# A change to a kernel

A Trainium2 kernel in Tile for eight cores. Each change is traced through the code before it is run; then its result is given, and at the end why.

## The inputs

From the reference program:

~~~python
kernel_name = 'mk_prb_d1_jaxref_r8_8d8976'
~~~

The reference program's inputs, by name, type and shape, before any split over the cores:

~~~text
L0_attn_x: bfloat16 [16, 256, 128]
L0_attn_Wq: bfloat16 [1024, 128]
L0_attn_Wk: bfloat16 [1024, 128]
L0_attn_Wv: bfloat16 [1024, 128]
L0_attn_Wa: bfloat16 [1024, 128]
L0_attn_ba: bfloat16 [1024]
L0_attn_Wb: bfloat16 [16, 128]
L0_attn_bb: bfloat16 [16]
L0_attn_Wg: bfloat16 [16, 128]
L0_attn_bg: bfloat16 [16]
L0_attn_WaR: bfloat16 [1024, 128]
L0_attn_baR: bfloat16 [1024]
L0_attn_Wo: bfloat16 [128, 1024]
L0_attn_ln_w: bfloat16 [128]
L0_attn_ln_b: bfloat16 [128]
L0_ffn_w1_w: bfloat16 [512, 128]
L0_ffn_w1_s: bfloat16 [512]
L0_ffn_w2_w: bfloat16 [512, 128]
L0_ffn_w2_s: bfloat16 [512]
L0_ffn_h1_w: bfloat16 [512, 512]
L0_ffn_h1_s: bfloat16 [512]
L0_ffn_h2_w: bfloat16 [512, 512]
L0_ffn_h2_s: bfloat16 [512]
L0_ffn_w3_w: bfloat16 [128, 512]
L0_ffn_w3_s: bfloat16 [128]
~~~

## The kernel

This version passes the check below.

~~~python
import numpy as np
import ml_dtypes
from contextlib import ExitStack
from concourse import mybir
ACT = mybir.ActivationFunctionType
ALU = mybir.AluOpType
BF = mybir.dt.bfloat16
F32 = mybir.dt.float32
LA_MAX = 220.0
def input_shard_spec():
    return {"L0_attn_x": (("core_a", "core_b", "hbm"), None, None)}
def _consts():
    i = np.arange(128)
    blk = i // 32
    same = (blk[:, None] == blk[None, :])
    tri = same * ((i[:, None] <= i[None, :]).astype(np.float32) - (i[:, None] % 32 <= 15).astype(np.float32))
    mid = ((blk[:, None] == np.arange(4)[None, :]) & (i[:, None] % 32 <= 15)).astype(np.float32)
    mid = np.concatenate([mid, np.zeros((128, 4), np.float32)], 1)
    s = (i % 32)[:, None]
    t = np.arange(32)[None, :]
    d = -(s < t).astype(np.float32)
    p = (s < t).astype(np.float32)
    q = (s <= t).astype(np.float32)
    i32 = (s == t).astype(np.float32)
    seln = np.zeros((128, 8, 32), np.float32)
    selb = np.zeros((128, 8, 128), np.float32)
    tcol = np.zeros((128, 4), np.float32)
    for hp in range(8):
        for par in range(2):
            seln[64 * par:64 * par + 64, hp, 2 * hp + par] = 1.0
            for ty in range(3):
                selb[32 * ty + 2 * hp + par, hp, 64 * par:64 * par + 64] = 1.0
    for ty, val in ((0, -0.5), (1, -1.0), (2, -1.0)):
        tcol[32 * ty:32 * ty + 32, ty] = val
    parts = [("ident", np.eye(128, dtype=np.float32)), ("tcol", tcol), ("trin", -tri), ("tria", tri), ("mid", mid),
             ("m96", np.concatenate([d, p, q], 1)), ("m64", np.concatenate([d, q], 1)), ("i32", i32),
             ("seln", seln.reshape(128, -1)), ("selb", selb.reshape(128, -1))]
    off, o = {}, 0
    for n, a in parts:
        off[n] = (o, o + a.shape[1])
        o += a.shape[1]
    return np.concatenate([a for _, a in parts], 1), off
def kernel(tc, ins, outs):
    nc = tc.nc
    V, S, G, T = nc.vector, nc.scalar, nc.gpsimd, nc.tensor
    I = {k[3:]: v for k, v in ins.items()}
    out = outs[0]
    with ExitStack() as es:
        c1 = es.enter_context(tc.sbuf_pool(name="c1", bufs=1))
        w2 = es.enter_context(tc.sbuf_pool(name="w2", bufs=2))
        wc = es.enter_context(tc.sbuf_pool(name="wc", bufs=2))
        pg = es.enter_context(tc.psum_pool(name="pg", bufs=6))
        p2 = es.enter_context(tc.psum_pool(name="p2", bufs=1))
        def ps(dt=F32):
            return pg.tile([128, 512 if dt == F32 else 1024], dt, name="ps", tag="ps")
        def mm(o, l, r, start=True, stop=True):
            return T.matmul(o, l, r, start=start, stop=stop, skip_group_check=True)
        def act(o, i, f, **kw):
            return S.activation(o, i, f, **kw)
        def cp(eng, o, i):
            if eng is S:
                S.copy(o, i)
            else:
                V.tensor_copy(out=o, in_=i)
        def tt(o, a, b, op, eng=V):
            eng.tensor_tensor(out=o, in0=a, in1=b, op=op)
        S.preload_act_table_set("natural_log_exp_and_others")
        xt = c1.tile([128, 4, 128], BF, name="xt")
        for hf in range(2):
            nc.sync.dma_start(out=xt[:, 2 * hf:2 * hf + 2, :], in_=I["attn_x"][:, hf * 128:(hf + 1) * 128, :].rearrange("b t d -> t b d"))
        carr, off = _consts()
        ct = nc.inline_tensor(carr.astype(ml_dtypes.bfloat16), name="kconsts")
        cst = c1.tile([128, carr.shape[1]], BF, name="cst")
        nsm = off["trin"][0]
        nc.sync.dma_start(out=cst[:, :nsm], in_=ct[:, :nsm])
        wn = {}
        def wload(n, tg, j, eng):
            if (tg, "t") not in wn:
                wn[tg, "t"] = w2.tile([128, 2, 8, 128], BF, name="n" + tg, tag=tg, bufs=1)
            eng.dma_start(out=wn[tg, "t"][:, j], in_=I["attn_" + n][:, :].rearrange("(r p) d -> p r d", p=128))
            wn[n] = wn[tg, "t"][:, j]
        wload("Wk", "kb", 0, nc.sync)
        wload("Wa", "qb", 0, nc.sync)
        nc.sync.dma_start(out=cst[:, nsm:], in_=ct[:, nsm:])
        barow = c1.tile([128, 2, 1024], BF, name="barow")
        ones = c1.tile([128, 128], BF, name="ones")
        bgb = c1.tile([128, 1], BF, name="bgb")
        bgn = c1.tile([32, 128], BF, name="bgn")
        V.memset(bgb[:], 0.0)
        V.memset(ones[:], 1.0)
        V.memset(barow[:], 0.0)
        lnwb = c1.tile([128, 2], BF, name="lnwb")
        G.dma_start(out=lnwb[:, 0:1], in_=I["attn_ln_w"][:].rearrange("(p o) -> p o", o=1))
        G.dma_start(out=lnwb[:, 1:2], in_=I["attn_ln_b"][:].rearrange("(p o) -> p o", o=1))
        G.dma_start(out=barow[0:1, 0, :], in_=I["attn_ba"][:].rearrange("(o p) -> o p", o=1))
        G.dma_start(out=bgb[32:48, :], in_=I["attn_bb"][:].rearrange("(p o) -> p o", o=1))
        G.dma_start(out=bgb[64:80, :], in_=I["attn_bg"][:].rearrange("(p o) -> p o", o=1))
        G.dma_start(out=bgn[0:16, :], in_=I["attn_Wb"][:, :])
        G.dma_start(out=bgn[16:32, :], in_=I["attn_Wg"][:, :])
        G.dma_start(out=barow[0:1, 1, :], in_=I["attn_baR"][:].rearrange("(o p) -> o p", o=1))
        wload("WaR", "qb", 1, G)
        wload("Wq", "kb", 1, G)
        wload("Wv", "tmp", 0, G)
        G.dma_start(out=wn["tmp", "t"][:, 1], in_=I["attn_Wo"][:, :].rearrange("p (r d) -> p r d", r=8))
        wn["Wo"] = wn["tmp", "t"][:, 1]
        def C(n):
            return cst[:, off[n][0]:off[n][1]]
        ident, trin, tria = C("ident"), C("trin"), C("tria")
        midm = C("mid")[:, 0:4]
        m96, m64, i32 = C("m96"), C("m64"), C("i32")
        seln = C("seln").rearrange("p (h m) -> p h m", h=8)
        def bc(m, n):
            return m.unsqueeze(1).to_broadcast([128, n, m.shape[1]])
        epst = c1.tile([128, 1], F32, name="epst")
        V.memset(epst[:], 1e-5)
        st = c1.tile([128, 4, 6], F32, name="st")
        mv = c1.tile([128, 4, 2], F32, name="mv")
        for k in range(4):
            V.bn_stats(out=st[:, k, :], in_=xt[:, k, :])
            V.bn_aggr(out=mv[:, k, :], in_=st[:, k, :])
        rs = c1.tile([128, 4, 4], F32, name="rs")
        act(rs[:, :, 0], mv[:, :, 1], ACT.Ln, bias=epst[:])
        act(rs[:, :, 0], rs[:, :, 0], ACT.Exp, scale=-0.5)
        tt(rs[:, :, 1], rs[:, :, 0], rs[:, :, 0], ALU.mult)
        tt(rs[:, :, 1], rs[:, :, 1], mv[:, :, 1], ALU.mult)
        act(rs[:, :, 2], rs[:, :, 1], ACT.Ln, bias=epst[:])
        act(rs[:, :, 2], rs[:, :, 2], ACT.Exp, scale=-0.5)
        tt(rs[:, :, 3], rs[:, :, 2], rs[:, :, 0], ALU.mult)
        xn2 = c1.tile([128, 4, 128], BF, name="xn2")
        for k in range(4):
            V.tensor_scalar(out=xn2[:, k, :], in0=xt[:, k, :], scalar1=mv[:, k, 0:1], scalar2=rs[:, k, 3:4], op0=ALU.subtract, op1=ALU.mult)
        lnf = c1.tile([128, 2], F32, name="lnf")
        V.tensor_copy(out=lnf[:], in_=lnwb[:])
        xn2T = c1.tile([128, 512], BF, name="xn2T")
        p_ = ps(BF)
        for k in range(4):
            T.transpose(p_[:, k * 128:(k + 1) * 128], xn2[:, k, :], ident)
        V.tensor_scalar(out=xn2T[:], in0=p_[:, 0:512], scalar1=lnf[:, 0:1], scalar2=lnf[:, 1:2], op0=ALU.mult, op1=ALU.add)
        nbg = c1.tile([128, 1], F32, name="nbg")
        lnbias = c1.tile([128, 1], F32, name="lnbias")
        V.memset(lnbias[0:32, :], 0.0)
        V.memset(lnbias[32:64, :], 1.0)
        V.memset(lnbias[64:128, :], 1.0)
        bgT = c1.tile([128, 2, 32], BF, name="bgT")
        V.memset(bgT[:], 0.0)
        def trans(dst, blocks, eng):
            p_ = ps(BF)
            for i, bl in enumerate(blocks):
                T.transpose(p_[:, i * 128:(i + 1) * 128], bl, ident)
            cp(eng, dst, p_[:, 0:128 * len(blocks)])
        WT = {}
        def wtrans(n, eng):
            WT[n] = c1.tile([128, 1024], BF, name="T" + n)
            trans(WT[n][:], [wn[n][:, r, :] for r in range(8)], eng)
        wtrans("Wk", S)
        wtrans("Wa", V)
        selb = w2.tile([128, 3, 1024], BF, name="selb", tag="selb", bufs=1)
        tcf = c1.tile([128, 4], F32, name="tcf")
        V.tensor_copy(out=tcf[:], in_=C("tcol"))
        for ty in range(3):
            G.tensor_scalar(out=selb[:, ty, :], in0=C("selb"), scalar1=tcf[:, ty:ty + 1], scalar2=None, op0=ALU.mult)
        wtrans("WaR", S)
        p_ = ps(BF)
        T.transpose(p_[:, 0:32], bgn[:], ident[0:32, 0:32])
        V.tensor_copy(out=bgT[:, :, 0:16], in_=p_[:, 0:32].rearrange("p (t h) -> p t h", t=2))
        V.tensor_scalar(out=nbg[:], in0=bgb[:], scalar1=-1.0, scalar2=None, op0=ALU.mult)
        Vt, Us, Ur, Ss, Sr, oT = {}, {}, {}, {}, {}, {}
        fsc = c1.tile([128, 2, 8, 2, 8], F32, name="fsc")
        H = [dict(), dict()]
        def alloc(hf):
            d = H[hf]
            d["KPQ"] = w2.tile([128, 8, 8, 96], BF, name="KPQ", tag="KPQ")
            d["KQR"] = w2.tile([128, 8, 8, 64], BF, name="KQR", tag="KQR")
            d["KnT"] = [w2.tile([128, 8, 4, 2, 32], BF, name=f"KnT{s}", tag=f"KnT{s}") for s in range(2)]
            d["Gpq"] = w2.tile([128, 32, 96], BF, name="Gpq", tag="Gpq")
            d["Gqr"] = w2.tile([128, 32, 64], BF, name="Gqr", tag="Gqr")
            d["MT"] = [w2.tile([128, 32, 32], BF, name=f"MT{s}", tag=f"MT{s}") for s in range(2)]
        def phaseA(hf):
            d = H[hf]
            alloc(hf)
            n0 = hf * 256
            xs = xn2T[:, n0:n0 + 256]
            kb = w2.tile([128, 8, 256], BF, name="kb", tag="kb", bufs=1)
            qb = w2.tile([128, 8, 256], BF, name="qb", tag="qb", bufs=1)
            sp = w2.tile([128, 2, 2, 1024], BF, name="sp", tag="sp", bufs=1)
            def proj(dst, W, eng):
                for h2 in range(4):
                    p_ = ps()
                    for j in range(2):
                        mm(p_[:, j * 256:(j + 1) * 256], WT[W][:, (2 * h2 + j) * 128:(2 * h2 + j + 1) * 128], xs)
                    cp(eng, dst[:, 2 * h2:2 * h2 + 2, :], p_[:].rearrange("p (j n) -> p j n", j=2))
                    yield
            def alpha(si, W):
                for b in range(2):
                    ea = sp[:, si, b, :]
                    for j in range(2):
                        p_ = ps()
                        mm(p_[:], ones[:], barow[:, si, j * 512:(j + 1) * 512], start=True, stop=False)
                        mm(p_[:], xn2T[:, n0 + b * 128:n0 + (b + 1) * 128], WT[W][:, j * 512:(j + 1) * 512], start=False, stop=True)
                        act(sp[:, si, b, j * 512:(j + 1) * 512], p_[:], ACT.Exp, scale=-1.0)
                        yield
                    V.tensor_scalar(out=ea, in0=ea, scalar1=LA_MAX, scalar2=None, op0=ALU.min)
                    act(ea, ea, ACT.Ln, bias=1.0)
            yield from proj(kb, "Wk", V)
            yield from alpha(0, "Wa")
            k2 = w2.tile([128, 8, 256], BF, name="k2", tag="tmp", bufs=1)
            tt(k2[:], kb[:], kb[:], ALU.mult)
            p_ = ps()
            mm(p_[32:64, 0:256], bgT[:, 0, :], xs)
            mm(p_[64:96, 0:256], bgT[:, 1, :], xs)
            for hp in range(8):
                mm(p_[0:32, 0:256], seln[:, hp, :], k2[:, hp, :], start=hp == 0, stop=hp == 7)
            E = w2.tile([96, 256], F32, name="E", tag="E", bufs=1)
            act(E[32:64, :], p_[32:64, 0:256], ACT.Exp, scale=-1.0, bias=nbg[32:64, :])
            act(E[64:96, :], p_[64:96, 0:256], ACT.Exp, scale=-1.0, bias=nbg[64:96, :])
            V.tensor_scalar(out=E[0:32, :], in0=p_[0:32, 0:256], scalar1=1e-24, scalar2=None, op0=ALU.max)
            V.tensor_scalar(out=E[:], in0=E[:], scalar1=1e30, scalar2=None, op0=ALU.min)
            F = w2.tile([96, 256], F32, name="F", tag="F", bufs=1)
            act(F[:], E[:], ACT.Ln, bias=lnbias[0:96, :])
            Fh = w2.tile([96, 256], BF, name="Fh", tag="Fh", bufs=1)
            Fl = w2.tile([96, 256], BF, name="Fl", tag="Fl", bufs=1)
            V.tensor_copy(out=Fh[:], in_=F[:])
            tt(Fl[:], F[:], Fh[:], ALU.subtract)
            yield
            if hf == 0:
                wtrans("Wq", V)
                wtrans("Wv", V)
                wtrans("Wo", S)
                yield
            yield from alpha(1, "WaR")
            rnb = w2.tile([128, 8, 256], BF, name="rnb", tag="tmp", bufs=1)
            def sb(ty, hp):
                return selb[0:96, ty, hp * 128:(hp + 1) * 128]
            for h2 in range(4):
                p_ = ps()
                for j in range(2):
                    mm(p_[:, j * 256:(j + 1) * 256], sb(0, 2 * h2 + j), Fh[:], start=True, stop=False)
                    mm(p_[:, j * 256:(j + 1) * 256], sb(0, 2 * h2 + j), Fl[:], start=False, stop=True)
                act(rnb[:, 2 * h2:2 * h2 + 2, :], p_[:].rearrange("p (j n) -> p j n", j=2), ACT.Exp)
                yield
            kh = kb
            tt(kh[:], kb[:], rnb[:], ALU.mult)
            yield from proj(qb, "Wq", V)
            AA = w2.tile([128, 2, 8, 8, 34], BF, name="AA", tag="AA", bufs=1)
            Ai = w2.tile([128, 2, 2, 8, 128], BF, name="Ai", tag="Ai", bufs=1)
            d["Kn"] = Kn = [Ai[:, s] for s in range(2)]
            KPQ, KQR = d["KPQ"], d["KQR"]
            pm = ps()
            pmv = pm[:, 0:128].rearrange("p (s h j) -> p s h j", s=2, h=8)
            for si in range(2):
                for hp in range(8):
                    for b in range(2):
                        mm(pmv[:, si, hp, b * 4:(b + 1) * 4], sp[:, si, b, hp * 128:(hp + 1) * 128], midm)
            RN = w2.tile([128, 2, 8, 2, 4], F32, name="RN", tag="RN")
            d["RN"] = RN
            act(AA[:, :, :, :, 1], pmv, ACT.Exp)
            act(RN[:].rearrange("p s h b c -> p s h (b c)"), pmv, ACT.Exp, scale=-1.0)
            yield
            kx = [None, None]
            for g in range(2):
                hs = slice(4 * g, 4 * g + 4)
                for hp in range(4 * g, 4 * g + 4):
                    pd = ps()
                    pdv = pd[:].rearrange("p (s n) -> p s n", s=2)
                    for si in range(2):
                        for b in range(2):
                            mm(pdv[:, si, b * 128:(b + 1) * 128], sp[:, si, b, hp * 128:(hp + 1) * 128], trin)
                    act(AA[:, :, hp, :, 2:34], pdv.rearrange("p s (j t) -> p s j t", j=8), ACT.Exp)
                    yield
                    pn = ps()
                    pnv = pn[:].rearrange("p (s n) -> p s n", s=2)
                    for si in range(2):
                        mm(pnv[:, si, :], sb(1 + si, hp), Fh[:], start=si == 0, stop=False)
                    for si in range(2):
                        for b in range(2):
                            mm(pnv[:, si, b * 128:(b + 1) * 128], sp[:, si, b, hp * 128:(hp + 1) * 128], tria, start=False, stop=True)
                    act(Ai[:, :, :, hp, :], pnv.rearrange("p s (b n) -> p s b n", b=2), ACT.Exp)
                    yield
                khv = kh[:, hs, :].rearrange("p h (j t) -> p h j t", j=8)
                qv = qb[:, hs, :].rearrange("p h (j t) -> p h j t", j=8)
                def av(si, o):
                    return AA[:, si, hs, :, o:o + 32]
                tt(KPQ[:, hs, :, 0:32], khv, av(0, 2), ALU.mult)
                for si in range(2):
                    for b in range(2):
                        tt(Kn[si][:, b, hs], kh[:, hs, b * 128:(b + 1) * 128], Kn[si][:, b, hs], ALU.mult)
                    if si == 0:
                        tt(KQR[:, hs, :, 0:32], khv, av(1, 2), ALU.mult)
                tt(KPQ[:, hs, :, 32:64], khv, av(0, 1), ALU.mult, G)
                tt(KPQ[:, hs, :, 64:96], qv, av(0, 2), ALU.mult, V if g else G)
                tt(KQR[:, hs, :, 32:64], qv, av(1, 2), ALU.mult, V if g == 0 else G)
                d["ready", g] = True
                yield
            fv = fsc[:, :, :, :, 4 * hf:4 * hf + 4]
            for si in range(2):
                A33 = AA[:, si].rearrange("p h (b c) x -> p h b c x", b=2)
                tt(fv[:, si, :, :, 0:3], A33[:, :, :, 0:3, 33], RN[:, si, :, :, 1:4], ALU.mult)
                if hf == 0:
                    V.tensor_copy(out=fsc[:, si, :, :, 3], in_=A33[:, :, :, 3, 33])
            Vn = w2.tile([128, 2, 2, 512], BF, name="Vn", tag="sp", bufs=1)
            wv = WT["Wv"][:].rearrange("k (h p i) -> k h p i", h=8, p=2)
            for b in range(2):
                for p in range(2):
                    p_ = ps()
                    mm(p_[:].rearrange("p (h i) -> p h i", h=8), xn2T[:, n0 + b * 128:n0 + b * 128 + 128], wv[:, :, p, :])
                    cp(V if p else S, Vn[:, b, p, :], p_[:])
                yield
            for cc in range(4):
                v_ = Vt[4 * hf + cc] = wc.tile([128, 512], BF, name="Vt", tag="Vt", bufs=5)
                for p in range(2):
                    for b in range(2):
                        y = 2 * p + b
                        nc.sync.dma_start(out=v_[32 * y:32 * y + 32, :], in_=Vn[32 * cc:32 * cc + 32, b, p, :])
            for si in range(2):
                kx = w2.tile([128, 2, 8, 128], BF, name="kx", tag="tmp", bufs=1)
                V.transpose(out=kx[:].rearrange("p b h n -> p (b h n)"), in_=Kn[si].rearrange("p b h n -> p (b h n)"))
                kt = d["KnT"][si]
                for p in range(2):
                    for b in range(2):
                        for hh in range(2):
                            nc.sync.dma_start(out=kt[32 * (2 * p + b):32 * (2 * p + b) + 32, :, :, hh, :],
                                              in_=kx[64 * p + 32 * hh:64 * p + 32 * hh + 32, b].rearrange("s h (c j) -> s h c j", c=4))
                yield
        YP = [(2 * p + b, p, b) for p in range(2) for b in range(2)]
        def inv(hf, si, g):
            d = H[hf]
            us = range(16 * g, 16 * g + 16)
            gs = slice(16 * g, 16 * g + 16)
            kn = d["Kn"][si]
            rhs = (d["KPQ"], d["KQR"])[si]
            tg = f"{si}{g}"
            gt, n, mask = ((d["Gpq"], 96, m96), (d["Gqr"], 64, m64))[si]
            G_ = gt[:, gs, :]
            per = 4 if si == 0 else 8
            P = wc.tile([128, 16, 32], BF, name="P", tag="P" + tg, bufs=1)
            PM = [wc.tile([128, 16, 64], BF, name=f"PM{i}", tag=f"PM{i}" + tg, bufs=1) for i in range(2)]
            for u0 in range(0, 16, per):
                p_ = ps()
                pv = p_[:, 0:per * n].rearrange("p (u n) -> p u n", n=n)
                for u in range(u0, u0 + per):
                    hp, cc = 4 * g + u // 4, u % 4
                    for y, p, b in YP:
                        mm(pv[32 * y:32 * y + 32, u - u0, :], kn[64 * p:64 * p + 64, b, hp, cc * 32:cc * 32 + 32],
                           rhs[64 * p:64 * p + 64, hp, b * 4 + cc, 0:n])
                tt(G_[:, u0:u0 + per, :], pv, bc(mask, per), ALU.mult)
                yield
            MT = d["MT"][si][:, gs, :]
            PT0 = G_[:, :, 0:32]
            fl = "p u n -> p (u n)"
            V.transpose(out=P[:], in_=PT0)
            tt(PM[0][:, :, 32:64], PT0, bc(i32, 16), ALU.add)
            yield
            def sq(rhs_, n):
                if n == 32:
                    pv = ps()[:].rearrange("p (u n) -> p u n", n=n)
                else:
                    pv = p2.tile([128, 1024], F32, name="pp2", tag="pp2")[:].rearrange("p (u n) -> p u n", n=n)
                for u in range(16):
                    for y in range(4):
                        q = slice(32 * y, 32 * y + 32)
                        mm(pv[q, u, :], P[q, u, :], rhs_[q, u, :])
                return pv
            def next_p(src, pv):
                cp(S, src, pv)
                V.transpose(out=P[:], in_=src)
            pv = sq(PT0, 32)
            next_p(PM[0][:, :, 0:32], pv)
            yield
            a = 0
            for k in range(3):
                o = 1 - a
                pv = sq(PM[a], 64)
                next_p(PM[o][:, :, 0:32], pv[:, :, 0:32])
                tt(PM[o][:, :, 32:64], pv[:, :, 32:64], PM[a][:, :, 32:64], ALU.add)
                yield
                a = o
            pv = sq(PM[a][:, :, 32:64], 32)
            tt(MT, pv, PM[a][:, :, 32:64], ALU.add)
            yield
        rr = {}
        def link(c, si):
            hf, cc = c // 4, c % 4
            d = H[hf]
            K = (d["KPQ"], d["KQR"])[si]
            Sh = (Ss, Sr)[si]
            Uh = (Us, Ur)[si]
            if c == 4:
                for b in range(2):
                    sv = Sh[4][b][:].rearrange("p (h i) -> p h i", h=8)
                    tt(sv, sv, d["RN"][:, si, :, b, 0].unsqueeze(2).to_broadcast([128, 8, 64]), ALU.mult)
            src = Vt[c][:] if si == 0 else rr[c][:]
            if c > 0:
                px = ps()
                for hp in range(8):
                    for y, p, b in YP:
                        mm(px[32 * y:32 * y + 32, hp * 64:(hp + 1) * 64], K[64 * p:64 * p + 64, hp, b * 4 + cc, 0:32],
                           Sh[c][b][64 * p:64 * p + 64, hp * 64:(hp + 1) * 64])
                rhs = wc.tile([128, 512], BF, name="rhs", tag=f"rhs{si}", bufs=1)
                tt(rhs[:], src, px[:], ALU.subtract)
                rh = rhs[:]
                yield
            else:
                rh = src
            pu = ps()
            U = Uh[c] = wc.tile([128, 512], BF, name=f"U{si}", tag=f"U{si}", bufs=3 - si)
            for hp in range(8):
                for y, p, b in YP:
                    q = slice(32 * y, 32 * y + 32)
                    mm(pu[q, hp * 64:(hp + 1) * 64], d["MT"][si][q, hp * 4 + cc, :], rh[q, hp * 64:(hp + 1) * 64])
            S.copy(U[:], pu[:])
            yield
            if c < 7:
                Sh[c + 1] = [wc.tile([128, 512], BF, name=f"S{si}{b}", tag=f"S{si}{b}", bufs=3 - si) for b in range(2)]
                for b in range(2):
                    pst = ps()
                    if c > 0:
                        mm(pst[:], ident, Sh[c][b][:], start=True, stop=False)
                    for hp in range(8):
                        for p in range(2):
                            q = slice(32 * (2 * p + b), 32 * (2 * p + b) + 32)
                            mm(pst[64 * p:64 * p + 64, hp * 64:(hp + 1) * 64],
                               d["KnT"][si][q, hp, cc].rearrange("s x j -> s (x j)"), U[q, hp * 64:(hp + 1) * 64], start=(c == 0), stop=True)
                    tt(Sh[c + 1][b][:].rearrange("p (h i) -> p h i", h=8), pst[:].rearrange("p (h i) -> p h i", h=8),
                       fsc[:, si, :, b, c].unsqueeze(2).to_broadcast([128, 8, 64]), ALU.mult)
                yield
            if si == 0:
                pp = ps()
                if c > 0:
                    for hp in range(8):
                        for y, p, b in YP:
                            mm(pp[32 * y:32 * y + 32, hp * 64:(hp + 1) * 64], K[64 * p:64 * p + 64, hp, b * 4 + cc, 32:64],
                               Sh[c][b][64 * p:64 * p + 64, hp * 64:(hp + 1) * 64], start=hp == 0, stop=False)
                for hp in range(8):
                    for y, p, b in YP:
                        q = slice(32 * y, 32 * y + 32)
                        mm(pp[q, hp * 64:(hp + 1) * 64], d["Gpq"][q, hp * 4 + cc, 32:64], U[q, hp * 64:(hp + 1) * 64],
                           start=(c == 0), stop=True)
                r_ = rr[c] = wc.tile([128, 512], BF, name="rr", tag="rr", bufs=2)
                tt(r_[:], Vt[c][:], pp[:], ALU.subtract)
                V.tensor_scalar(out=r_[:], in0=r_[:], scalar1=1.0, scalar2=-1.0, op0=ALU.min, op1=ALU.max)
                yield
        def ochunk(c):
            hf, cc = c // 4, c % 4
            d = H[hf]
            for b in range(2):
                if cc == 0:
                    oT[hf, b] = wc.tile([128, 8, 128], BF, name="oT", tag=f"oT{b}", bufs=1)
                po = ps()
                pv = po[:, 0:256].rearrange("p (h n) -> p h n", h=8)
                if c > 0:
                    for hp in range(8):
                        for p in range(2):
                            q = slice(64 * p, 64 * p + 64)
                            mm(pv[q, hp, :], Ss[c][b][q, hp * 64:(hp + 1) * 64], d["KPQ"][q, hp, b * 4 + cc, 64:96], start=hp == 0, stop=False)
                            mm(pv[q, hp, :], Sr[c][b][q, hp * 64:(hp + 1) * 64], d["KQR"][q, hp, b * 4 + cc, 32:64], start=False, stop=False)
                for hp in range(8):
                    for p in range(2):
                        q = slice(64 * p, 64 * p + 64)
                        y = slice(32 * (2 * p + b), 32 * (2 * p + b) + 32)
                        mm(pv[q, hp, :], Us[c][y, hp * 64:(hp + 1) * 64], d["Gpq"][y, hp * 4 + cc, 64:96], start=(c == 0 and hp == 0), stop=False)
                        mm(pv[q, hp, :], Ur[c][y, hp * 64:(hp + 1) * 64], d["Gqr"][y, hp * 4 + cc, 32:64], start=False, stop=True)
                S.copy(oT[hf, b][:, :, cc * 32:(cc + 1) * 32], pv)
                yield
            if cc == 3:
                outproj(hf)
                yield
        res = c1.tile([128, 4, 128], F32, name="res")
        def ffn():
            fA = w2.tile([128, 2, 4, 512], BF, name="fA", tag="AA", bufs=1)
            fB = w2.tile([128, 3584], BF, name="fB", tag="sp", bufs=1)
            fn = {"h1": fA[:, 0], "h2": fA[:, 1], "w1": fB[:, 0:512].rearrange("p (r d) -> p r d", r=4),
                  "w2": fB[:, 512:1024].rearrange("p (r d) -> p r d", r=4)}
            nw3, w3s = fB[:, 2048:2560], fB[:, 2560:3072]
            fsb = c1.tile([128, 17], BF, name="fsb")
            for i, n in enumerate(("w1", "w2", "h1", "h2")):
                nc.sync.dma_start(out=fsb[:, 4 * i:4 * i + 4], in_=I["ffn_%s_s" % n][:].rearrange("(o p) -> p o", p=128))
            nc.sync.dma_start(out=fsb[:, 16:17], in_=I["ffn_w3_s"][:].rearrange("(p o) -> p o", o=1))
            for n in ("w1", "w2", "h1", "h2"):
                nc.sync.dma_start(out=fn[n], in_=I["ffn_%s_w" % n][:, :].rearrange("(r p) d -> p r d", p=128))
            nc.sync.dma_start(out=nw3, in_=I["ffn_w3_w"][:, :])
            ft = w2.tile([128, 4, 512], BF, name="ft", tag="selb", bufs=1)
            xn = ft[:, 0].rearrange("p (k d) -> p k d", k=4)
            xnf = w2.tile([128, 4, 128], F32, name="xnf", tag="tmp", bufs=1)
            for k in range(4):
                G.tensor_scalar(out=xnf[:, k, :], in0=xt[:, k, :], scalar1=mv[:, k, 0:1], scalar2=rs[:, k, 0:1], op0=ALU.subtract, op1=ALU.mult)
            G.tensor_copy(out=xn, in_=xnf[:])
            tt(res[:], xnf[:], xt[:], ALU.add, G)
            yield
            fs = c1.tile([128, 17], F32, name="fs")
            V.tensor_copy(out=fs[:], in_=fsb[:])
            xnT = ft[:, 1]
            trans(xnT, [xn[:, k, :] for k in range(4)], V)
            yield
            w1T = ft[:, 2]
            w2T = ft[:, 3]
            trans(w1T, [fn["w1"][:, r, :] for r in range(4)], V)
            yield
            trans(w2T, [fn["w2"][:, r, :] for r in range(4)], S)
            yield
            hT = {}
            hTt = w2.tile([128, 2, 4, 512], BF, name="hTt", tag="Ai", bufs=1)
            for i, n in enumerate(("h1", "h2")):
                hT[n] = hTt[:, i]
                for ib in range(0, 4, 2):
                    p_ = ps(BF)
                    for j in range(2):
                        for ob in range(4):
                            T.transpose(p_[:, j * 512 + ob * 128:j * 512 + (ob + 1) * 128], fn[n][:, ob, (ib + j) * 128:(ib + j + 1) * 128], ident)
                    cp(V if ib else S, hT[n][:, ib:ib + 2, :], p_[:].rearrange("p (j n) -> p j n", j=2))
                    yield
            V.tensor_scalar(out=w3s, in0=nw3, scalar1=fs[:, 16:17], scalar2=None, op0=ALU.mult)
            w3T = fB[:, 3072:3584].rearrange("p (a b) -> p a b", a=4)
            trans(fB[:, 3072:3584], [w3s[:, i * 128:(i + 1) * 128] for i in range(4)], V)
            yield
            s1 = w2.tile([128, 4, 512], BF, name="s1", tag="kb", bufs=1)
            for ob in range(4):
                pa = ps()
                mm(pa[:], w1T[:, ob * 128:(ob + 1) * 128], xnT)
                act(s1[:, ob, :], pa[:], ACT.Silu, scale=fs[:, ob:ob + 1])
                pb = ps()
                mm(pb[:], w2T[:, ob * 128:(ob + 1) * 128], xnT)
                V.scalar_tensor_tensor(out=s1[:, ob, :], in0=pb[:], scalar=fs[:, 4 + ob:5 + ob], in1=s1[:, ob, :], op0=ALU.mult, op1=ALU.mult)
                yield
            cur = s1
            for li, n in enumerate(("h1", "h2")):
                nx = w2.tile([128, 4, 512], BF, name="g" + n, tag=("qb", "tmp")[li], bufs=1)
                for ob in range(4):
                    pa = ps()
                    for ib in range(4):
                        mm(pa[:], hT[n][:, ib, ob * 128:(ob + 1) * 128], cur[:, ib, :], start=ib == 0, stop=ib == 3)
                    act(nx[:, ob, :], pa[:], ACT.Gelu, scale=fs[:, 8 + 4 * li + ob:9 + 4 * li + ob])
                    yield
                cur = nx
            pf = ps()
            for k in range(4):
                for ib in range(4):
                    mm(pf[:, k * 128:(k + 1) * 128], cur[:, ib, k * 128:(k + 1) * 128], w3T[:, ib, :], start=ib == 0, stop=ib == 3)
            tt(res[:], res[:], pf[:].rearrange("p (k d) -> p k d", k=4), ALU.add)
            yield
        att = {}
        def outproj(hf):
            WoT = WT["Wo"][:].rearrange("p (h d) -> p h d", h=8)
            pf = ps()
            for b in range(2):
                for hp in range(8):
                    mm(pf[:, b * 128:(b + 1) * 128], oT[hf, b][:, hp, :], WoT[:, hp, :], start=hp == 0, stop=hp == 7)
            if hf == 0:
                att[hf] = c1.tile([128, 256], F32, name="att")[:]
                S.copy(att[hf], pf[:, 0:256])
            else:
                att[hf] = pf[:, 0:256]
        def outphase(hf):
            mine = c1.tile([128, 2, 128], BF, name=f"mine{hf}")
            tt(mine[:], att[hf].rearrange("p (b d) -> p b d", b=2), res[:, 2 * hf:2 * hf + 2, :], ALU.add)
            every = w2.tile([128, 8, 256], BF, name=f"every{hf}", tag=("kb", "qb")[hf], bufs=1)
            with tc.collective(replica_groups=[list(range(8))], shared_outs=[every[:]], sems=1) as cc:
                (recv,) = cc.sems
                cc.remote_dma_broadcast_einops(every[:], mine[:].rearrange("p b d -> p (b d)"), remote_sem=recv, repeat="R p f -> S p R f")
                cc.wait_inc(recv, 16, acquire=[every[:]])
            nc.sync.dma_start(out=out[:, hf * 128:(hf + 1) * 128, :].rearrange("r t d -> t r d"),
                              in_=every[:].rearrange("p r (b d) -> p (r b) d", b=2))
        def rrobin(*gens):
            gens = list(gens)
            while gens:
                for g_ in list(gens):
                    try:
                        next(g_)
                    except StopIteration:
                        gens.remove(g_)
        def until(gen, cond):
            for _ in gen:
                if cond():
                    return
        def lockstep(*gens):
            gens = list(gens)
            while gens:
                for g_ in list(gens):
                    try:
                        next(g_)
                    except StopIteration:
                        gens.remove(g_)
                yield
        def links(lo, hi, rtail):
            for c in range(lo, hi):
                gl = [link(c, 0)]
                if c > 0:
                    gl.append(link(c - 1, 1))
                yield from lockstep(*gl)
                if c > 0:
                    yield from ochunk(c - 1)
            if rtail:
                yield from link(hi - 1, 1)
                yield from ochunk(hi - 1)
        def mix(*pairs):
            live = [[g_, w_, 0.0] for g_, w_ in pairs]
            while live:
                for e in list(live):
                    e[2] += e[1]
                    while e[2] >= 1:
                        e[2] -= 1
                        try:
                            next(e[0])
                        except StopIteration:
                            live.remove(e)
                            break
                yield
        def run(gen):
            for _ in gen:
                pass
        def seq(*gens):
            for g_ in gens:
                yield from g_
        a0 = phaseA(0)
        until(a0, lambda: H[0].get(("ready", 0)))
        i00, i10 = inv(0, 0, 0), inv(0, 1, 0)
        until(mix((a0, 1), (i00, 0.4), (i10, 0.4)), lambda: H[0].get(("ready", 1)))
        a1 = phaseA(1)
        inv0 = lockstep(i00, i10, inv(0, 0, 1), inv(0, 1, 1))
        until(mix((inv0, 1), (a0, 1)), lambda: a0.gi_frame is None)
        alive = lambda g_: g_.gi_frame is not None
        m = mix((inv0, 1), (a1, 2))
        until(m, lambda: not alive(inv0))
        def a1gen():
            for _ in a1:
                yield
                if H[1].get(("ready", 1)):
                    break
            yield from lockstep(a1, inv(1, 0, 0), inv(1, 1, 0), inv(1, 0, 1), inv(1, 1, 1))
        run(mix((links(0, 4, False), 1), (a1gen(), 1)))
        run(mix((links(4, 8, True), 1), (ffn(), 1)))
        outphase(0)
        outphase(1)
~~~

## The check

Each version is built for the chip and then run in the instruction-level simulator with its race detector on. The run must end, and the outputs must be finite and agree with the reference within bounds. A version can fail by a data race, a semaphore race, a deadlock, NaN or inf, wrong values, a read of memory that it has not written, or a refusal by the build. The simulator fills memory that was never written with NaN and refuses most reads of bytes that still belong to an earlier tile. Tile gives a tile its slot at its first write; tiles of one tag take their slots in the order in which the code first writes them, while other ready work may be reordered; a deadlock over slots is found when the kernel is built. The race detector takes semaphore waits and drains, with what follows from them, as order. Queue order serves between TensorE's matmuls and transposes, except in the row-tile case below; on another engine it does not order a compute instruction's write after an earlier compute instruction's read, whatever the distance. It also counts as data races, when nothing orders them, two engines on one PSUM bank and 32-partition quadrant, reads included; two matmuls from different row tiles of one tiling mode into one bank and quadrant; and two Pool instructions in which different Q7 cores both read or both write the same 16 partitions, the cores being counted from each operand's start partition. A wait on an engine's compute instruction covers its earlier compute instructions. Most reads of SBUF or PSUM bytes last written under another tensor's name are refused, padding included.

## Change 1, to the kernel above

~~~diff
--- before.py
+++ after.py
@@ -24,15 +24,13 @@
     i32 = (s == t).astype(np.float32)
     seln = np.zeros((128, 8, 32), np.float32)
     selb = np.zeros((128, 8, 128), np.float32)
-    tcol = np.zeros((128, 4), np.float32)
     for hp in range(8):
         for par in range(2):
             seln[64 * par:64 * par + 64, hp, 2 * hp + par] = 1.0
             for ty in range(3):
-                selb[32 * ty + 2 * hp + par, hp, 64 * par:64 * par + 64] = 1.0
-    for ty, val in ((0, -0.5), (1, -1.0), (2, -1.0)):
-        tcol[32 * ty:32 * ty + 32, ty] = val
-    parts = [("ident", np.eye(128, dtype=np.float32)), ("tcol", tcol), ("trin", -tri), ("tria", tri), ("mid", mid),
+                selb[32 * ty + 2 * hp + par, hp, 64 * par:64 * par + 64] = (-0.5, -1.0, -1.0)[ty]
+    par = (blk[:, None] % 2 == np.arange(2)[None, :]).astype(np.float32)
+    parts = [("par", par), ("ident", np.eye(128, dtype=np.float32)), ("trin", -tri), ("tria", tri), ("mid", mid),
              ("m96", np.concatenate([d, p, q], 1)), ("m64", np.concatenate([d, q], 1)), ("i32", i32),
              ("seln", seln.reshape(128, -1)), ("selb", selb.reshape(128, -1))]
     off, o = {}, 0
@@ -82,22 +80,24 @@
         wload("Wk", "kb", 0, nc.sync)
         wload("Wa", "qb", 0, nc.sync)
         nc.sync.dma_start(out=cst[:, nsm:], in_=ct[:, nsm:])
-        barow = c1.tile([128, 2, 1024], BF, name="barow")
-        ones = c1.tile([128, 128], BF, name="ones")
+        barow = c1.tile([128, 1024], BF, name="barow")
+        ones = c1.tile([128, 2, 128], BF, name="ones")
         bgb = c1.tile([128, 1], BF, name="bgb")
         bgn = c1.tile([32, 128], BF, name="bgn")
         V.memset(bgb[:], 0.0)
-        V.memset(ones[:], 1.0)
+        V.memset(ones[:], 0.0)
+        V.memset(ones[0:1, 0, :], 1.0)
+        V.memset(ones[32:33, 1, :], 1.0)
         V.memset(barow[:], 0.0)
         lnwb = c1.tile([128, 2], BF, name="lnwb")
         G.dma_start(out=lnwb[:, 0:1], in_=I["attn_ln_w"][:].rearrange("(p o) -> p o", o=1))
         G.dma_start(out=lnwb[:, 1:2], in_=I["attn_ln_b"][:].rearrange("(p o) -> p o", o=1))
-        G.dma_start(out=barow[0:1, 0, :], in_=I["attn_ba"][:].rearrange("(o p) -> o p", o=1))
+        G.dma_start(out=barow[0:1, :], in_=I["attn_ba"][:].rearrange("(o p) -> o p", o=1))
         G.dma_start(out=bgb[32:48, :], in_=I["attn_bb"][:].rearrange("(p o) -> p o", o=1))
         G.dma_start(out=bgb[64:80, :], in_=I["attn_bg"][:].rearrange("(p o) -> p o", o=1))
         G.dma_start(out=bgn[0:16, :], in_=I["attn_Wb"][:, :])
         G.dma_start(out=bgn[16:32, :], in_=I["attn_Wg"][:, :])
-        G.dma_start(out=barow[0:1, 1, :], in_=I["attn_baR"][:].rearrange("(o p) -> o p", o=1))
+        G.dma_start(out=barow[32:33, :], in_=I["attn_baR"][:].rearrange("(o p) -> o p", o=1))
         wload("WaR", "qb", 1, G)
         wload("Wq", "kb", 1, G)
         wload("Wv", "tmp", 0, G)
@@ -154,11 +154,8 @@
             trans(WT[n][:], [wn[n][:, r, :] for r in range(8)], eng)
         wtrans("Wk", S)
         wtrans("Wa", V)
-        selb = w2.tile([128, 3, 1024], BF, name="selb", tag="selb", bufs=1)
-        tcf = c1.tile([128, 4], F32, name="tcf")
-        V.tensor_copy(out=tcf[:], in_=C("tcol"))
-        for ty in range(3):
-            G.tensor_scalar(out=selb[:, ty, :], in0=C("selb"), scalar1=tcf[:, ty:ty + 1], scalar2=None, op0=ALU.mult)
+        par = c1.tile([128, 2], F32, name="par")
+        V.tensor_copy(out=par[:], in_=C("par"))
         wtrans("WaR", S)
         p_ = ps(BF)
         T.transpose(p_[:, 0:32], bgn[:], ident[0:32, 0:32])
@@ -174,7 +171,7 @@
             d["KnT"] = [w2.tile([128, 8, 4, 2, 32], BF, name=f"KnT{s}", tag=f"KnT{s}") for s in range(2)]
             d["Gpq"] = w2.tile([128, 32, 96], BF, name="Gpq", tag="Gpq")
             d["Gqr"] = w2.tile([128, 32, 64], BF, name="Gqr", tag="Gqr")
-            d["MT"] = [w2.tile([128, 32, 32], BF, name=f"MT{s}", tag=f"MT{s}") for s in range(2)]
+            d["MT"] = [w2.tile([128, 32, 64], BF, name=f"MT{s}", tag=f"MT{s}") for s in range(2)]
         def phaseA(hf):
             d = H[hf]
             alloc(hf)
@@ -195,7 +192,7 @@
                     ea = sp[:, si, b, :]
                     for j in range(2):
                         p_ = ps()
-                        mm(p_[:], ones[:], barow[:, si, j * 512:(j + 1) * 512], start=True, stop=False)
+                        mm(p_[:], ones[:, si, :], barow[:, j * 512:(j + 1) * 512], start=True, stop=False)
                         mm(p_[:], xn2T[:, n0 + b * 128:n0 + (b + 1) * 128], WT[W][:, j * 512:(j + 1) * 512], start=False, stop=True)
                         act(sp[:, si, b, j * 512:(j + 1) * 512], p_[:], ACT.Exp, scale=-1.0)
                         yield
@@ -230,12 +227,12 @@
             yield from alpha(1, "WaR")
             rnb = w2.tile([128, 8, 256], BF, name="rnb", tag="tmp", bufs=1)
             def sb(ty, hp):
-                return selb[0:96, ty, hp * 128:(hp + 1) * 128]
+                return C("selb")[32 * ty:32 * ty + 32, hp * 128:(hp + 1) * 128]
             for h2 in range(4):
                 p_ = ps()
                 for j in range(2):
-                    mm(p_[:, j * 256:(j + 1) * 256], sb(0, 2 * h2 + j), Fh[:], start=True, stop=False)
-                    mm(p_[:, j * 256:(j + 1) * 256], sb(0, 2 * h2 + j), Fl[:], start=False, stop=True)
+                    mm(p_[:, j * 256:(j + 1) * 256], sb(0, 2 * h2 + j), Fh[0:32, :], start=True, stop=False)
+                    mm(p_[:, j * 256:(j + 1) * 256], sb(0, 2 * h2 + j), Fl[0:32, :], start=False, stop=True)
                 act(rnb[:, 2 * h2:2 * h2 + 2, :], p_[:].rearrange("p (j n) -> p j n", j=2), ACT.Exp)
                 yield
             kh = kb
@@ -270,7 +267,7 @@
                     pn = ps()
                     pnv = pn[:].rearrange("p (s n) -> p s n", s=2)
                     for si in range(2):
-                        mm(pnv[:, si, :], sb(1 + si, hp), Fh[:], start=si == 0, stop=False)
+                        mm(pnv[:, si, :], sb(1 + si, hp), Fh[32 * si + 32:32 * si + 64, :], start=si == 0, stop=False)
                     for si in range(2):
                         for b in range(2):
                             mm(pnv[:, si, b * 128:(b + 1) * 128], sp[:, si, b, hp * 128:(hp + 1) * 128], tria, start=False, stop=True)
@@ -309,7 +306,7 @@
                 v_ = Vt[4 * hf + cc] = wc.tile([128, 512], BF, name="Vt", tag="Vt", bufs=5)
                 for p in range(2):
                     for b in range(2):
-                        y = 2 * p + b
+                        y = 2 * b + p
                         nc.sync.dma_start(out=v_[32 * y:32 * y + 32, :], in_=Vn[32 * cc:32 * cc + 32, b, p, :])
             for si in range(2):
                 kx = w2.tile([128, 2, 8, 128], BF, name="kx", tag="tmp", bufs=1)
@@ -318,10 +315,10 @@
                 for p in range(2):
                     for b in range(2):
                         for hh in range(2):
-                            nc.sync.dma_start(out=kt[32 * (2 * p + b):32 * (2 * p + b) + 32, :, :, hh, :],
+                            nc.sync.dma_start(out=kt[32 * (2 * b + p):32 * (2 * b + p) + 32, :, :, hh, :],
                                               in_=kx[64 * p + 32 * hh:64 * p + 32 * hh + 32, b].rearrange("s h (c j) -> s h c j", c=4))
                 yield
-        YP = [(2 * p + b, p, b) for p in range(2) for b in range(2)]
+        YP = [(2 * b + p, p, b) for p in range(2) for b in range(2)]
         def inv(hf, si, g):
             d = H[hf]
             us = range(16 * g, 16 * g + 16)
@@ -332,8 +329,8 @@
             gt, n, mask = ((d["Gpq"], 96, m96), (d["Gqr"], 64, m64))[si]
             G_ = gt[:, gs, :]
             per = 4 if si == 0 else 8
-            P = wc.tile([128, 16, 32], BF, name="P", tag="P" + tg, bufs=1)
-            PM = [wc.tile([128, 16, 64], BF, name=f"PM{i}", tag=f"PM{i}" + tg, bufs=1) for i in range(2)]
+            PB = wc.tile([128, 16, 64], BF, name="PB", tag="PB" + tg, bufs=1)
+            PM = wc.tile([128, 16, 64], BF, name="PM", tag="PM" + tg, bufs=1)
             for u0 in range(0, 16, per):
                 p_ = ps()
                 pv = p_[:, 0:per * n].rearrange("p (u n) -> p u n", n=n)
@@ -344,11 +341,19 @@
                            rhs[64 * p:64 * p + 64, hp, b * 4 + cc, 0:n])
                 tt(G_[:, u0:u0 + per, :], pv, bc(mask, per), ALU.mult)
                 yield
-            MT = d["MT"][si][:, gs, :]
+            def pair(dst, src):
+                V.tensor_scalar(out=dst[:, :, 0:32], in0=src, scalar1=par[:, 0:1], scalar2=None, op0=ALU.mult)
+                act(dst[:, :, 32:64], src, ACT.Copy, scale=par[:, 1:2])
+            def ptile():
+                return wc.tile([128, 16, 32], BF, name="P", tag="P", bufs=2)
+            def transp(src):
+                P = ptile()
+                V.transpose(out=P[:], in_=src)
+                pair(PB, P[:])
             PT0 = G_[:, :, 0:32]
             fl = "p u n -> p (u n)"
-            V.transpose(out=P[:], in_=PT0)
-            tt(PM[0][:, :, 32:64], PT0, bc(i32, 16), ALU.add)
+            transp(PT0)
+            tt(PM[:, :, 32:64], PT0, bc(i32, 16), ALU.add)
             yield
             def sq(rhs_, n):
                 if n == 32:
@@ -356,26 +361,24 @@
                 else:
                     pv = p2.tile([128, 1024], F32, name="pp2", tag="pp2")[:].rearrange("p (u n) -> p u n", n=n)
                 for u in range(16):
-                    for y in range(4):
-                        q = slice(32 * y, 32 * y + 32)
-                        mm(pv[q, u, :], P[q, u, :], rhs_[q, u, :])
+                    for b in range(2):
+                        q = slice(64 * b, 64 * b + 64)
+                        mm(pv[q, u, :], PB[q, u, :], rhs_[q, u, :])
                 return pv
-            def next_p(src, pv):
-                cp(S, src, pv)
-                V.transpose(out=P[:], in_=src)
             pv = sq(PT0, 32)
-            next_p(PM[0][:, :, 0:32], pv)
-            yield
-            a = 0
+            cp(S, PM[:, :, 0:32], pv)
+            transp(PM[:, :, 0:32])
+            yield
             for k in range(3):
-                o = 1 - a
-                pv = sq(PM[a], 64)
-                next_p(PM[o][:, :, 0:32], pv[:, :, 0:32])
-                tt(PM[o][:, :, 32:64], pv[:, :, 32:64], PM[a][:, :, 32:64], ALU.add)
-                yield
-                a = o
-            pv = sq(PM[a][:, :, 32:64], 32)
-            tt(MT, pv, PM[a][:, :, 32:64], ALU.add)
+                pv = sq(PM, 64)
+                cp(S, PM[:, :, 0:32], pv[:, :, 0:32])
+                transp(PM[:, :, 0:32])
+                tt(PM[:, :, 32:64], pv[:, :, 32:64], PM[:, :, 32:64], ALU.add)
+                yield
+            pv = sq(PM[:, :, 32:64], 32)
+            M = ptile()
+            tt(M[:], pv, PM[:, :, 32:64], ALU.add)
+            pair(d["MT"][si][:, gs, :], M[:])
             yield
         rr = {}
         def link(c, si):
@@ -402,10 +405,10 @@
             else:
                 rh = src
             pu = ps()
-            U = Uh[c] = wc.tile([128, 512], BF, name=f"U{si}", tag=f"U{si}", bufs=3 - si)
+            U = Uh[c] = wc.tile([128, 512], BF, name=f"U{si}", tag=f"U{si}", bufs=2)
             for hp in range(8):
-                for y, p, b in YP:
-                    q = slice(32 * y, 32 * y + 32)
+                for b in range(2):
+                    q = slice(64 * b, 64 * b + 64)
                     mm(pu[q, hp * 64:(hp + 1) * 64], d["MT"][si][q, hp * 4 + cc, :], rh[q, hp * 64:(hp + 1) * 64])
             S.copy(U[:], pu[:])
             yield
@@ -417,7 +420,7 @@
                         mm(pst[:], ident, Sh[c][b][:], start=True, stop=False)
                     for hp in range(8):
                         for p in range(2):
-                            q = slice(32 * (2 * p + b), 32 * (2 * p + b) + 32)
+                            q = slice(32 * (2 * b + p), 32 * (2 * b + p) + 32)
                             mm(pst[64 * p:64 * p + 64, hp * 64:(hp + 1) * 64],
                                d["KnT"][si][q, hp, cc].rearrange("s x j -> s (x j)"), U[q, hp * 64:(hp + 1) * 64], start=(c == 0), stop=True)
                     tt(Sh[c + 1][b][:].rearrange("p (h i) -> p h i", h=8), pst[:].rearrange("p (h i) -> p h i", h=8),
@@ -456,7 +459,7 @@
                 for hp in range(8):
                     for p in range(2):
                         q = slice(64 * p, 64 * p + 64)
-                        y = slice(32 * (2 * p + b), 32 * (2 * p + b) + 32)
+                        y = slice(32 * (2 * b + p), 32 * (2 * b + p) + 32)
                         mm(pv[q, hp, :], Us[c][y, hp * 64:(hp + 1) * 64], d["Gpq"][y, hp * 4 + cc, 64:96], start=(c == 0 and hp == 0), stop=False)
                         mm(pv[q, hp, :], Ur[c][y, hp * 64:(hp + 1) * 64], d["Gqr"][y, hp * 4 + cc, 32:64], start=False, stop=True)
                 S.copy(oT[hf, b][:, :, cc * 32:(cc + 1) * 32], pv)
@@ -478,7 +481,7 @@
             for n in ("w1", "w2", "h1", "h2"):
                 nc.sync.dma_start(out=fn[n], in_=I["ffn_%s_w" % n][:, :].rearrange("(r p) d -> p r d", p=128))
             nc.sync.dma_start(out=nw3, in_=I["ffn_w3_w"][:, :])
-            ft = w2.tile([128, 4, 512], BF, name="ft", tag="selb", bufs=1)
+            ft = w2.tile([128, 4, 512], BF, name="ft", tag="KnT0")
             xn = ft[:, 0].rearrange("p (k d) -> p k d", k=4)
             xnf = w2.tile([128, 4, 128], F32, name="xnf", tag="tmp", bufs=1)
             for k in range(4):
~~~

### Trace

1. The hunks in order.
- `_consts`: `tcol` goes, `selb` carries -0.5/-1/-1, and `par` (128x2) becomes the first constant.
- `barow` becomes [128,1024] with rows 0 and 32 filled; `ones` becomes [128,2,128] with one row set per stream.
- The scaled SBUF tile `selb` and `tcf` go; an F32 tile `par` comes.
- `MT` doubles to 64 columns.
- `alpha` takes `ones[:, si, :]`.
- `sb` returns 32 rows of the constant; the matmuls into `p_` and `pn` take 32-row slices of `Fh`/`Fl`.
- The quadrant index changes from `2 * p + b` to `2 * b + p` in `Vt`, `KnT`, `YP`, `pst` and `ochunk`.
- `inv`: `PB`, a single `PM`, tag `P` with two slots, and 64-row matmuls.
- `link`: `U` gets 2 slots and 64-row `pu` matmuls.
- `ft` moves to tag `KnT0`.

2. Constants. `par` takes columns 0:2 and `ident` 2:130, so `nsm = off["trin"][0]` is 130. The first load covers `par` and `ident`, the second the rest. In `_consts` the loop variable `par` is rebound only after its loops. The values -0.5 and -1 are exact in bf16. Every read of `C("par")` follows a DMA write under the name `cst`.

3. Bias. For si=1, does the matmul add baR only? `ones[:, 1, :]` is zero except row 32, and `barow[32:33]` holds baR; row 0 holds ba and meets zeros there. The other rows were zeroed before the DMAs. The sum over K=128 gives baR. For si=0 row 0 gives ba. The memset of row 32 starts at a quadrant boundary. Correct.

4. Norm broadcast into `p_`. `sb(0, ·)` is rows 0:32 of the constant, with `Fh[0:32]` and `Fl[0:32]`. Rows 16:32 of that selector are zero and `Fh` is finite. All four matmuls of a bank sit at row position 0, one row tile. The value equals that of the old 96-row form, whose other rows were scaled by unused entries of `selb` that were zero for that head only in matching rows. Checking that last phrase: in the old code `tcol` zeroed the rows of the other types, so the two forms do agree.

5. Gate broadcast into `pn`. The lines are `mm(pnv[:, si, :], sb(1 + si, hp), Fh[32 * si + 32:32 * si + 64, :], start=si == 0, stop=False)`. For hp=0, si=0: the stationary operand is `C("selb")[32:64, 0:128]`, the moving operand `Fh[32:64, 0:256]`, the output `pn` columns 0:256 on 128 partitions. For si=1: rows 64:96 of both, output columns 256:512. The operands' start partitions match, and 32 and 64 are legal row positions.
- Is it one bank? `ps()` gives 512 fp32, 2 KiB, so `pnv[:, 0]` and `pnv[:, 1]` share one bank, and both cover all four quadrants.
- Is it one tiling mode? Both have K=32 and M=128, so both use a 32-row tile; the positions are (32,0) and (64,0), which are different row tiles.
- Does anything stand between them? They are consecutive TensorE instructions in `for si in range(2)`. There is no dependency through SBUF, and the full-K `tria` matmuls come only after both.
- Can queue order close it? The Trainium skill's PSUM page states that different row tiles may not access one bank at the same time and that software must synchronise them; it measured `PSUM_COLLISION` from two such writes into one bank and quadrant. The check likewise excepts row tiles from TensorE queue order.
The old operands were `selb[0:96, ...]` and `Fh[:]`, both from row 0, so both lay in one row tile. The new pair is unordered, for hp=0 to 7 in each half: 16 occurrences.

6. Do the other row-tiled matmuls collide under the new index? In `px` and the first part of `pp`, 64-row tiles p write quadrant y=2b+p: p=0 writes 0 and 2, p=1 writes 1 and 3, so each quadrant sees one p. In `inv` the Gram matmuls follow the same map. In `pst`, for b=0 the rows 0:32 go to partitions 0:64 and rows 32:64 to partitions 64:128: one 32-row tile per quadrant. `ochunk` has the same layout per b. These stay apart; the 64-row group next to a 32-row group is a different mode.

7. Does the pair layout compute the same product? `PB` rows 0:32 (par 0) hold P in columns 0:32 and zero in 32:64; rows 32:64 hold the reverse. A matmul over 64 rows thus multiplies each 32-row block by its own P. `pu` at `64 * b` uses `MT` built the same way. `Vt`, `KnT` and `ochunk` all use `2 * b + p`, so the layout is consistent.

8. In-place `PM`. `sq(PM, 64)` is issued before `cp` overwrites columns 0:32; the last `tt` reads and writes columns 32:64 at equal addresses. Tracked accesses order the rest. `pair`'s two halves of `dst` are disjoint, each scaled by a [128,1] F32 operand.

9. Slots. Tag `P` has two slots, but each `P` or `M` is written and consumed between two yields, so interleaved `inv` generators need no more. `U0` with 2 slots: in `links`, `ochunk(c)` is traced before `link(c + 2, 0)` writes, so the older slot can be released. `ft` is third on `KnT0`; its slot was half 0's, last read by `link(3, 0)`, traced before `ffn`. It needs 4096 bytes, the same as `KnT0`. Net SBUF in KiB: -6 `selb`, -2 `barow`, +0.25 `ones`, +8 `MT`, +4 `PB`, -8 `PM`, +2 `P`, -1 `U`: it shrinks.

10. Weighing. No value error, slot cycle or unwritten read appears. The pair of step 5 is certain on every schedule, since the two matmuls are adjacent and nothing waits between them. The forecast is a data race: two different row tiles writing one PSUM bank and its quadrants in `pn`.

Verdict before the run: it fails with a data race (chance of passing: 5 in 100).

### Result

The version failed with a data race.

~~~text
concourse.bass_interp.WorkerRaceCondition: Worker process crashed during simulation: 1 (exit code 1), 2 (exit code 1), 3 (exit code 1), 4 (exit code 1), 5 (exit code 1), 6 (exit code 1), 7 (exit code 1), 8 (exit code 1)
Worker 1 raised bass_rust.PsumBankConflict: PSUM bank conflict (core 0): PE WRITE(ps_435) and the earlier PE WRITE(ps_435) both use PSUM bank 3, partitions 0-31, and nothing orders them: the earlier instruction is PE instruction #296 and engine PE is only synchronized with PE instructions through #210. PSUM collision: two Tensor Engine matmuls from different row tiles (stationary operands at SBUF partitions 32 and 64, tiling mode 32x128) write the same PSUM bank quadrant (partitions 0-127 and 0-127) without ordering. The PE array runs different row tiles of one tiling mode concurrently; on trn [cut]
Prior Instruction I-436 :  PE Matmult wait:S[DVE_88]>=48 out=[dt.float32@ps_435_set:[[512, 128], [1, 256]]] in=[dt.bfloat16@Fh_292_set+8192:[[256, 32], [1, 256]], dt.bfloat16@cst_113_set+60554:[[1866, 32], [1, 128]]] start_tensor_calc=True stop_tensor_calc=False tile_size=(32, 128) tile_position=(32, 0) ldweights=False  layer=timed_kernel
Current Instruction I-437 :  PE Matmult out=[dt.float32@ps_435_set+256:[[512, 128], [1, 256]]] in=[dt.bfloat16@Fh_292_set+16384:[[256, 32], [1, 256]], dt.bfloat16@cst_113_set+120266:[[1866, 32], [1, 128]]] start_tensor_calc=False stop_tensor_calc=False tile_size=(32, 128) tile_position=(64, 0) ldweights=False  layer=timed_kernel
Prior Instruction Traceback:
File "kernel.py", line 617, in kernel
until(a0, lambda: H[0].get(("ready", 0)))
File "kernel.py", line 574, in until
for _ in gen:
File "kernel.py", line 270, in phaseA
mm(pnv[:, si, :], sb(1 + si, hp), Fh[32 * si + 32:32 * si + 64, :], start=si == 0, stop=False)
~~~

## Trying a fix

Step 5 found this fault: `ps_435` is `pn` in bank 3, I-436 is the `si = 0` selector matmul at row position 32 and I-437 the `si = 1` one at 64, both mode 32x128. Giving each stream its own bank keeps the 32-row selectors.

~~~diff
--- before.py
+++ after.py
@@ -265,12 +265,10 @@
                     act(AA[:, :, hp, :, 2:34], pdv.rearrange("p s (j t) -> p s j t", j=8), ACT.Exp)
                     yield
-                    pn = ps()
-                    pnv = pn[:].rearrange("p (s n) -> p s n", s=2)
                     for si in range(2):
-                        mm(pnv[:, si, :], sb(1 + si, hp), Fh[32 * si + 32:32 * si + 64, :], start=si == 0, stop=False)
-                    for si in range(2):
+                        pn = ps()
+                        mm(pn[:, 0:256], sb(1 + si, hp), Fh[32 * si + 32:32 * si + 64, :], start=True, stop=False)
                         for b in range(2):
-                            mm(pnv[:, si, b * 128:(b + 1) * 128], sp[:, si, b, hp * 128:(hp + 1) * 128], tria, start=False, stop=True)
-                    act(Ai[:, :, :, hp, :], pnv.rearrange("p s (b n) -> p s b n", b=2), ACT.Exp)
+                            mm(pn[:, b * 128:(b + 1) * 128], sp[:, si, b, hp * 128:(hp + 1) * 128], tria, start=False, stop=True)
+                        act(Ai[:, si, :, hp, :], pn[:, 0:256].rearrange("p (b n) -> p b n", b=2), ACT.Exp)
                     yield
                 khv = kh[:, hs, :].rearrange("p h (j t) -> p h j t", j=8)
~~~

Each `pn` now sees one 32-row tile and then full-row `tria` matmuls, another mode. `start=True` clears each bank once, before its own sums. A reused slot waits for the activation that read it. One more `ps` tile per head pair draws on six slots, each released after one read, so no slot cycle appears. SBUF is unchanged. The remaining risk is a hidden fault in the paired `inv` layout, not yet reached by the failed run. Chance of passing: 87 in 100.

The patched version passed the check.

The run confirms that a bank per stream removes the conflict and that no second fault was hidden in the simulator; the patched version was not run on a chip. The patch cures the fault and adds no wait for its own sake. It gives up the single `Exp` over both streams, now two per `hp`. In the forecast, "each released after one read" holds for `pn` but not for every `ps` tile: `pm` is read by two activations. No other printed place needs the same repair.

## Why change 1 failed

The deciding rule, from the Trainium skill's PSUM page and the check, is that different row tiles of one tiling mode may not write one bank and quadrant unsynchronised; TensorE queue order does not help. Before the change, the 96-row operands both began at row 0, which protected these lines. A chip would be harmed: the skill measured error 1004 at 4 or more fp32 columns, and these have 256.

The trace in hindsight. Step 5 decided it, and its count of 16 pairs holds: 8 `hp` in each of 2 halves.

Step 4 has one loose phrase, which it puts right itself: "zero for that head only in matching rows". In the old kernel `tcol` zeroed the other types' rows for every head.

The slot and size figures of step 9 recount correctly: 4096 bytes for `ft` and `KnT0`, and a net fall of 2.75 KiB for the items listed. The patched version leaves the quadrant map, the paired `PB` and the slot counts unchanged, so its pass settles steps 6 to 9 for the check, not for the chip.

To carry over. When a change shortens a matmul's contraction so that it runs in a 32-row or 64-row tile, note the start partition of each operand and check that matmuls sharing a PSUM bank and quadrant do not come from different row tiles of one tiling mode without a wait.
